# Linear attention, context cross-attention, pooling and a routed expert feed-forward

A Trainium2 kernel in raw Bass, and a series of changes to it. Each change is traced through the code, then its result is given.

The kernel handles the batch in pairs of sequences, one sequence in each half of the 128 partitions. A first loop computes linear attention, a second one cross-attends each pair to its context chunks, and later stages pool the result, route rows to experts and run the expert tiles. Each engine has its own program: the tensor engine (PE) writes PSUM, the scalar engine (ACT) and vector engine (DVE) copy PSUM out and do the arithmetic, Pool makes constants and elementwise products, and DMAs move the rows. Counting semaphores order everything across engines, and `link` makes the DVE wait for its own instruction. Loop bodies are written for integer and register indices, and `before` and `after` drop waits or steps at the ends.

## The inputs

The reference program's inputs, by name, type and shape:

~~~text
x: float32 [32, 56, 128]
ctx_1024: float32 [32, 1500, 128]
L0_attn_Wq: float32 [128, 128]
L0_attn_Wk: float32 [128, 128]
L0_attn_Wv: float32 [128, 128]
L0_attn_Wo: float32 [128, 128]
L0_attn_bo: float32 [128]
L0_attn_proj: float32 [16, 32, 8]
L0_xattn_w_sim: float32 [384]
L0_xattn_b_sim: float32 [1]
L0_xattn_W_qv: float32 [512, 128]
L0_xattn_b_qv: float32 [128]
L0_ffn_Wr1: float32 [128, 64]
L0_ffn_br1: float32 [64]
L0_ffn_ln_scale: float32 [64]
L0_ffn_ln_bias: float32 [64]
L0_ffn_Wr2: float32 [64, 8]
L0_ffn_br2: float32 [8]
L0_ffn_W1: float32 [8, 128, 1024]
L0_ffn_b1: float32 [8, 1024]
L0_ffn_W2: float32 [8, 512, 128]
L0_ffn_b2: float32 [8, 128]
~~~

## The kernel

This version passes the check below. Parts that the changes do not touch are left out, as marked.

~~~python
from contextlib import ExitStack
import concourse.bass as bass
from concourse import mybir
F32 = mybir.dt.float32
BF16 = mybir.dt.bfloat16
I32 = mybir.dt.int32
U32 = mybir.dt.uint32
ALU = mybir.AluOpType
ACT = mybir.ActivationFunctionType
AX = mybir.AxisListType
P = 128
HALF = 64
def tiles(eng, count, ring, body, head=4):
    turns = (count - head - ring) // ring
    for t in range(head):
        body(t, t % ring)
    if turns > 0:
        with eng.Fori(head, head + ring * (turns - 1) + 1, ring) as t0:
            for k in range(ring):
                body(t0 + k, (head + k) % ring)
    for t in range(head + ring * max(turns, 0), count):
        body(t, t % ring)
def before(t, n):
    return isinstance(t, int) and t < n
def after(t, n, count):
    return isinstance(t, int) and t + n >= count
def build(nc, a, out):
    B, T, D = a["x"].shape
    J = a["ctx_1024"].shape[1]
    H, DK, M = 16, 8, 32
    HM = H * M
    PAIRS = B // 2
    CH = 12
    JP = J // CH
    CG = 4
    NG = CH // CG
    W = CG * JP
    QT = 4
    QW = QT * P
    CR = 4
    E = a["L0_ffn_W1"].shape[0]
    R1 = D // 2
    F = a["L0_ffn_W2"].shape[1]
    FT = F // P
    NT = PAIRS * P
    FULL = B * T // P
    KT = 2 * B * T // P + E - 1
    assert (D, T, J, JP * CH) == (P, 56, 1500, J) and JP <= P and B * T % P == 0
    accd = [nc.dram_tensor(f"accumulated{i}", (NT, D), F32, kind="Internal").ap() for i in range(2)]
    x2d = nc.dram_tensor("x2_rows", (NT, D + E), F32, kind="Internal").ap()
    with ExitStack() as ctx:
        def sb(name, shape, dt=F32):
            return ctx.enter_context(nc.sbuf_tensor(name, shape, dt))
        def sem(name):
            return ctx.enter_context(nc.semaphore(name))
        PS = ctx.enter_context(nc.psum_tensor("PS", [P, 8, 512], F32))
        ident = sb("ident", [P, P])
        ones_bf = sb("ones_bf", [P, P], BF16)
        below = sb("below", [P, P], BF16)
        headmask = sb("headmask", [P, H])
        kvmask = sb("kvmask", [P, 4, 2, 4, DK + 1])
        iota = sb("iota", [P, P])
        iota1 = sb("iota1", [P, KT])
        iota_bf = sb("iota_bf", [P, P], BF16)
        line1 = sb("line1", [P, 1])
        real = sb("real", [P, 1])
        eps5 = sb("eps5", [P, 1])
        eps6 = sb("eps6", [P, 1])
        zero = sb("zero", [P, P])
        wqkvT = sb("wqkvT", [P, 3, P])
# ... lines 71 to 165 left out
        ekf = sb("ekf", [P, KT])
        eki = sb("eki", [P, KT], I32)
        which = wide[:, 0].rearrange("p t i -> p (t i)").bitcast(BF16).rearrange("p (n i) -> p n i", i=P)
        what = turned[:, 0:2 * PAIRS * KT].bitcast(BF16).rearrange("p (n c k) -> p n c k", n=2 * PAIRS, c=2)
        hits = mid[:, KT * E + E * FULL:KT * (E + 2 * PAIRS) + E * FULL].rearrange("p (n k) -> p n k", k=KT)
        hi1 = sb("hi1", [P, 2 * PAIRS])
        lo = sb("lo", [P, 2 * PAIRS])
        gates = sb("gates", [P, 2, PAIRS, E])
        w2s = arena[:, 0:E * FT * D].rearrange("p (e f d) -> p e f d", e=E, f=FT)
        w1t = arena[:, E * FT * D:E * FT * D + 4 * F].rearrange("p (u f) -> p u f", u=2)
        gidx = sb("gidx", [P, KT], U32)
        sidx = sb("sidx", [P, KT], U32)
        tmpk = sb("tmpk", [P, KT])
# ... lines 179 to 222 left out
        def over_tiles(v):
            return v[:, :].unsqueeze(1).broadcast_to([P, QT, R1])
        NC = 2 * PAIRS // 4
# ... lines 226 to 239 left out
        def experts(eng, first, count=1):
            return nc.values_load_multi_w_load_instructions(
                eki[0:1, bass.ds(first, count)], engines=[eng.engine], min_val=0, max_val=E - 1,
                skip_runtime_bounds_check_because="they are counted from 0 up and cut off at E - 1 when computed")[1]
        FIRST = [(projT[:, :], a["projT"]), (wqk[:, 0, :], a["L0_attn_Wq"]), (wqk[:, 1, :], a["L0_attn_Wk"])]
        CONSTS = [
# ... lines 246 to 248 left out
        LATE = [
# ... lines 250 to 261 left out
        ATTENTION_CONSTS = 12
        POOL_CONSTS = 22
        @block.sync
        def _(sp):
# ... lines 266 to 298 left out
            sp.dma_start(accd[1].rearrange("(p t) d -> p t d", t=PAIRS),
                         zero[:, :].unsqueeze(1).broadcast_to([P, PAIRS, D])).then_inc(d_zero, 16)
            with sp.Fori(CR, PAIRS - CR + 1, CR) as p0:
                for k in range(CR):
# ... lines 303 to 325 left out
        @block.gpsimd
        def _(pool):
            pool.memset(xT[:, :, :], 0.0).then_inc(pool_consts, 1)
            pool.memset(xn_in[:, :, :], 0.0).then_inc(pool_consts, 1)
            pool.memset(ident[:, :], 0.0).then_inc(pool_consts, 1)
            pool.memset(headmask[:, :], 1.0).then_inc(pool_consts, 1)
            pool.memset(kvmask[:, :, :, :, :].rearrange("p a b h c -> p (a b) h c"), 1.0).then_inc(pool_consts, 1)
            pool.memset(vv[:, :, :, :, :, :], 0.0).then_inc(pool_consts, 1)
            pool.memset(eps6[:, :], 1e-6).then_inc(pool_consts, 1)
            pool.wait_ge(pool_consts, 7)
            pool.affine_select(out=headmask[:, :], in_=headmask[:, :], compare_op=ALU.is_ge, fill=0.0, base=0,
                               pattern=[[-DK, H]], channel_multiplier=1).then_inc(pool_consts, 1)
            pool.affine_select(out=ident[:, :], in_=ident[:, :], compare_op=ALU.not_equal, fill=1.0, base=0,
                               pattern=[[-1, P]], channel_multiplier=1).then_inc(pool_consts, 1)
            pool.affine_select(out=kvmask[:, :, :, :, :].rearrange("p a b h c -> p (a b) h c"), in_=kvmask[:, :, :, :, :].rearrange("p a b h c -> p (a b) h c"), compare_op=ALU.is_ge, fill=0.0, base=0,
                               pattern=[[0, 8], [-M, 4], [0, DK + 1]], channel_multiplier=1).then_inc(pool_consts, 1)
            pool.wait_ge(pool_consts, 10)
            pool.affine_select(out=headmask[:, :], in_=headmask[:, :], compare_op=ALU.is_ge, fill=0.0, base=DK - 1,
                               pattern=[[DK, H]], channel_multiplier=-1).then_inc(pool_consts, 1)
            pool.affine_select(out=kvmask[:, :, :, :, :].rearrange("p a b h c -> p (a b) h c"), in_=kvmask[:, :, :, :, :].rearrange("p a b h c -> p (a b) h c"), compare_op=ALU.is_ge, fill=0.0,
                               base=M - 1, pattern=[[0, 8], [M, 4], [0, DK + 1]],
                               channel_multiplier=-1).then_inc(pool_consts, 1)
            pool.memset(wr2[:, :, :], 0.0).then_inc(pool_consts, 1)
            pool.memset(eps5[:, :], 1e-5).then_inc(pool_consts, 1)
            pool.memset(ba[:, :, :], 0.0).then_inc(pool_consts, 1)
            pool.memset(ones_bf[:, :], 1.0).then_inc(pool_consts, 1)
            pool.memset(below[:, :], 1.0).then_inc(pool_consts, 1)
            pool.memset(zero[:, :], 0.0).then_inc(pool_consts, 1)
            pool.iota(iota[:, :], [[1, P]], base=0, channel_multiplier=0,
                      allow_small_or_imprecise_dtypes=True).then_inc(pool_consts, 1)
            pool.iota(iota1[:, :], [[1, KT]], base=1, channel_multiplier=0,
                      allow_small_or_imprecise_dtypes=True).then_inc(pool_consts, 1)
            pool.iota(line1[:, :], [[0, 1]], base=1, channel_multiplier=1,
                      allow_small_or_imprecise_dtypes=True).then_inc(pool_consts, 1)
            pool.wait_ge(pool_consts, 21)
            pool.affine_select(out=below[:, :], in_=below[:, :], compare_op=ALU.is_ge, fill=0.0, base=-1,
                               pattern=[[1, P]], channel_multiplier=-1).then_inc(pool_consts, 1)
            pool.wait_ge(consts_loaded, 16 * len(CONSTS))
            def attention(t, k):
                x = k % 2
                pool.wait_ge(x_loaded[x], 16 * (t - x) + 32)
# ... lines 367 to 371 left out
            def key_epsilon(t, x):
                pool.wait_ge(a_exp, t + 1)
                pool.tensor_tensor(phi[:, x, HM:2 * HM], phi[:, x, HM:2 * HM], eps6[:, :].broadcast_to([P, HM]),
                                   ALU.add).then_inc(a_phi, 1)
            tiles(pool, PAIRS, 4, attention)
            key_epsilon(PAIRS - 1, 1)
            def products(p):
                pool.wait_ge(b_hqT, p + 1)
                pool.tensor_tensor(x3[:, p], xnT[:, p], hqT[:, p], ALU.mult).then_inc(h_x3, 1)
            def cross(p, k):
                pool.wait_ge(b_xn, p + 1)
                pool.tensor_copy(rows[:, p], xn[:, k % 2]).then_inc(b_rows, 1)
                pool.wait_ge(b_nm, p + 1)
                pool.wait_ge(b_rs, p + 1)
                pool.tensor_tensor(rm_all[:, bass.ds(p, 1)], rs[:, k % 2], nm[:, k % 2], ALU.subtract).then_inc(b_rm, 1)
                if not before(p, 1):
                    products(p - 1)
# ... lines 389 to 419 left out
            def copy_gather_index(k, u):
                if not before(k, 2):
                    pool.wait_ge(gathered[u], 8 * (k - u))
                pool.tensor_copy(gs[:, u], gidx[:, bass.ds(k, 1)]).then_inc(f_gs, 1)
# ... lines 424 to 429 left out
            LAG = 5
# ... lines 431 to 462 left out
            for q in range(PAIRS // QT):
                part = slice(q * QT, (q + 1) * QT)
                pool.wait_ge(o_in[q], 32)
                pool.tensor_tensor(x2[:, part], wide[:, 0, part], wide[:, 1, part], ALU.add).then_inc(o_sum, 1)
        @block.scalar
        def _(act):
            for i in range(2):
                act.wait_ge(composite, i + 1)
                act.activation(wfeat[:, i], psF[:, i * HM:(i + 1) * HM], ACT.Copy,
                               scale=float(DK) ** -0.5).then_inc(composite_sb, 1)
            act.wait_ge(pool_consts, ATTENTION_CONSTS)
            def features(t, k):
                act.wait_ge(a_sub, 2 * t + 2)
                act.activation(phi[:, k], phi[:, k], ACT.Exp).then_inc(a_exp, 1)
            def phT_copy(t, k):
                act.wait_ge(a_phT, t + 1)
                if not before(t, 2):
                    act.wait_ge(a_num, t - 1)
                act.activation(phT[:, k], psT, ACT.Identity, bias=eps6[:, :]).then_inc(a_phTs, 1)
            def mT_copy(t, k):
                act.wait_ge(a_mT, t + 1)
                if not before(t, 2):
                    act.wait_ge(a_wo, t - 1)
                act.activation(mgT[:, k], psW[:, 0:P], ACT.Copy).then_inc(a_mTs, 1)
            def attention(t, k):
                if not before(t, 3):
                    mT_copy(t - 3, 1 - k)
                act.wait_ge(a_qkv, t + 1)
                if not before(t, 2):
                    act.wait_ge(a_nrm, t - 1)
                act.activation(sq[:, k], psQ[:, 0:2 * P], ACT.Square, scale=float(2 * DK) ** -0.5).then_inc(a_sq, 1)
                if not before(t, 2):
                    act.wait_ge(a_kv, t - 1)
                for b in range(2):
                    rows = slice(b * HALF, (b + 1) * HALF)
                    act.activation(vv[rows, k, :, b, :, 0:DK],
                                   psQ[rows, 2 * P:3 * P].rearrange("p (g h d) -> p g h d", g=4, h=4),
                                   ACT.Copy).then_inc(a_v, 1)
                if not before(t, 1):
                    features(t - 1, 1 - k)
# ... lines 503 to 506 left out
            phT_copy(PAIRS - 1, 1)
            def ready_table(function):
                act.activation(spare[:, :], eps6[:, :], function)
            def deviations(n, first, end):
                act.wait_ge(ln_ag, n)
                act.activation(rstd[:, first:end], mv[:, first:end, 1], ACT.Sqrt, bias=eps5[:, :]).then_inc(ln_sd, 1)
            def turned_x(p):
                act.wait_ge(b_XT, p + 1)
                act.activation(xnT[:, p], psO, ACT.Copy).then_inc(b_xnT, 1)
            def turned_ctx(p, u, g):
                act.wait_ge(b_T, 6 * p + g + 1)
                if g == 0 and not before(p, 2):
                    act.wait_ge(b_S, NG * (p - 1))
                act.activation(cxT[:, u, g // 3, g % 3 * W:(g % 3 + 1) * W], psC[:, 0], ACT.Copy).then_inc(b_evA, 1)
            def hq_turned(p):
                act.wait_ge(b_HT, p + 1)
                act.activation(hqT[:, p], psO, ACT.Copy).then_inc(b_hqT, 1)
            def exponentials(p, u, g):
                if g == 0:
                    act.wait_ge(b_nm, p + 1)
                    if not before(p, 2):
                        act.wait_ge(b_sum, p - 1)
                if not before(p, 1):
                    act.wait_ge(b_ET, NG * (p - 1) + g + 1)
                act.activation(ex[:, g * W:(g + 1) * W], psS[:, g], ACT.Exp, bias=nm[:, u],
                               accum_out=s3[:, u, g:g + 1]).then_inc(b_exp, 1)
            def cross(p, k):
                u = k % 2
                exponentials(p, u, 1)
                if not before(p, 1):
                    hq_turned(p - 1)
                if not after(p, 2, PAIRS):
                    turned_ctx(p + 2, u, 0)
                if not after(p, 1, PAIRS):
                    turned_x(p + 1)
                exponentials(p, u, 2)
                act.wait_ge(b_ET, NG * p + 2)
                if not before(p, 1):
                    act.wait_ge(b_pv, p)
                act.activation(etT[0:JP, 1], psE[0:JP, 1].rearrange("p (c i) -> p c i", c=CG),
                               ACT.Copy).then_inc(b_etA, 1)
                if not after(p, 2, PAIRS):
                    turned_ctx(p + 2, u, 2)
                    turned_ctx(p + 2, u, 4)
                if not after(p, 1, PAIRS):
                    exponentials(p + 1, 1 - u, 0)
                act.wait_ge(b_pv, p + 1)
                act.wait_ge(b_rz, p + 1)
                if not before(p, 1):
                    act.wait_ge(b_HT, p)
                act.activation(hq[:, :], psO, ACT.Copy, scale=rz[:, u]).then_inc(b_hq, 1)
            mT_copy(PAIRS - 2, 0)
            act.wait_ge(pool_consts, POOL_CONSTS)
            turned_ctx(0, 0, 0)
            turned_ctx(0, 0, 2)
            mT_copy(PAIRS - 1, 1)
            turned_ctx(0, 0, 4)
            deviations(1, 0, PAIRS)
            turned_ctx(1, 1, 0)
            turned_x(0)
            ready_table(ACT.Exp)
            turned_ctx(1, 1, 2)
            turned_ctx(1, 1, 4)
            exponentials(0, 0, 0)
            for p in range(CR):
                cross(p, p)
            with act.Fori(CR, PAIRS - 2 * CR + 1, CR) as p0:
                for k in range(CR):
                    cross(p0 + k, k)
# ... lines 576 to 578 left out
            act.wait_ge(h_tr, 1)
            act.activation(rT[:, :, :], PS[0:PAIRS, 6, 0:P].rearrange("p (u i) -> p u i", u=2), ACT.Copy).then_inc(h_cp, 1)
            act.wait_ge(h_sub, 1)
            act.activation(ba[:, :, 0:T], rT[:, :, 0:T], ACT.Exp).then_inc(h_ex, 1)
            def deviations_z(q):
                part = slice(q * QT, (q + 1) * QT)
                act.wait_ge(ln_ag, q + 2)
                act.activation(rstd[:, part], mv[:, part, 1], ACT.Sqrt, bias=eps5[:, :]).then_inc(ln_sd, 1)
# ... lines 587 to 592 left out
            def x2_turned(q):
                act.wait_ge(d_T, q + 1)
                if q >= 2:
                    act.wait_ge(d_h, q - 1)
                act.activation(x2s[:, q % 2], PS[:, q, :], ACT.Copy).then_inc(d_cp, 1)
            def squares(q):
                part = slice(q * QT, (q + 1) * QT)
                act.wait_ge(r_hc, q + 1)
                act.activation(rt1[:, part], rt0[:, part], ACT.Square).then_inc(r_sq, 1)
            def deviations_h(q):
                part = slice(q * QT, (q + 1) * QT)
                act.wait_ge(r_vs, q + 1)
                act.activation(rstat[:, 1, part], rstat[:, 1, part], ACT.Sqrt, bias=eps6[:, :],
                               scale=1.0 / R1).then_inc(r_sd, 1)
            deviations_z(0)
            x2_rows(0)
# ... lines 609 to 632 left out
            for i in range(2):
                act.wait_ge(r_T, i + 1)
                act.activation(hrT[:, i * QT:(i + 1) * QT].rearrange("p q n -> p (q n)"), PS[:, i, :],
                               ACT.Copy).then_inc(r_Tc, 1)
            act.wait_ge(r_dif, 1)
            act.activation(pw[:, 1], pw[:, 0], ACT.Exp).then_inc(r_exp, 1)
            ready_table(ACT.Gelu_apprx_tanh)
            def rows_turned(k, u):
                act.wait_ge(f_X, k + 1)
                if not before(k, 2):
                    act.wait_ge(f_H1, k - 1)
                act.activation(xgT[:, u], psX[:, u], ACT.Copy).then_inc(f_xT, 1)
            def gate_weights(k, u, e):
                if not before(k, 2):
                    act.wait_ge(f_H2, k - 1)
                act.activation(w1t[:, u, F:2 * F], w1s[:, e, F:2 * F], ACT.Copy).then_inc(f_wA, 1)
            def gelus(k, u, e):
                act.wait_ge(f_H2, k + 1)
# ... lines 651 to 656 left out
            def expert_tile(k, u, last=False):
# ... lines 658 to 663 left out
                gelus(k, u, this)
            act.wait_ge(r_experts, 1)
            act.wait_ge(w1_loaded, 16 * E)
            act.wait_ge(b_pv, PAIRS)
# ... lines 668 to 682 left out
        def _(pe):
            pe.wait_ge(first_loaded, 16 * len(FIRST))
            pe.wait_ge(dve_consts, 5)
            for i in range(2):
                pe.matmul(psF[:, i * HM:(i + 1) * HM], wqk[:, i, :], pblk[:, :, :].rearrange("p h m -> p (h m)"),
                          start=True, stop=True).then_inc(composite, 1)
            pe.wait_ge(consts_loaded, 16 * len(CONSTS))
            pe.wait_ge(pool_consts, ATTENTION_CONSTS)
            def kv_and_turn(t, k):
                pe.wait_ge(a_exp, t + 1)
                if not before(t, 1):
                    pe.wait_ge(a_phTs, t)
                for g in range(4):
                    last = pe.transpose(psT[:, g * P:(g + 1) * P], phi[:, k, g * P:(g + 1) * P], ident[:, :])
                last.then_inc(a_phT, 1)
                pe.wait_ge(a_v, 2 * t + 2)
                pe.wait_ge(a_phi, t + 1)
                if not before(t, 1):
                    pe.wait_ge(a_kvm, t)
                for g in range(4):
                    last = pe.matmul(psKV[:, g].rearrange("p b c -> p (b c)"), phi[:, k, HM + g * P:HM + (g + 1) * P],
                                     vv[:, k, g].rearrange("p b h c -> p (b h c)"), start=True, stop=True)
                last.then_inc(a_kv, 1)
            def numerators(t, k):
                pe.wait_ge(a_phTs, t + 1)
                pe.wait_ge(a_kvm, t + 1)
                if not before(t, 1):
                    pe.wait_ge(a_mg, t)
                for g in range(4):
                    for b in range(2):
                        last = pe.matmul(psN[b * HALF:(b + 1) * HALF, g * 36:g * 36 + 36],
                                         phT[:, k, g * P + b * HALF:g * P + (b + 1) * HALF],
                                         kvs[:, k, g, b], start=True, stop=True)
                last.then_inc(a_num, 1)
            def turn_merged(t, k):
                pe.wait_ge(a_mg, t + 1)
                if not before(t, 1):
                    pe.wait_ge(a_res, t)
                pe.transpose(psW[:, 0:P], mg[:, k], ident[:, :]).then_inc(a_mT, 1)
            def out_projection(t, k):
                pe.wait_ge(a_mTs, t + 1)
                pe.matmul(psW[:, P:2 * P], mgT[:, k], woT[:, :], start=True, stop=True).then_inc(a_wo, 1)
            def attention(t, k):
# ... lines 726 to 728 left out
                    pe.wait_ge(a_v, 2 * t)
                pe.matmul(psQ[:, 0:3 * P], xT[:, k], wqkvT[:, :, :].rearrange("p a b -> p (a b)"),
                          start=True, stop=True).then_inc(a_qkv, 1)
                if not before(t, 3):
                    out_projection(t - 3, 1 - k)
                for i, done in enumerate((a_featQ, a_feat)):
                    if before(t, 1):
                        pe.wait_ge(composite_sb, i + 1)
                    else:
                        pe.wait_ge(a_sub, 2 * t - 1 + i)
                    pe.matmul(psF[:, i * HM:(i + 1) * HM], xT[:, k], wfeat[:, i, :], start=True,
                              stop=True).then_inc(done, 1)
                if not before(t, 2):
                    numerators(t - 2, k)
                if not before(t, 1):
# ... lines 744 to 746 left out
            def turn_x(p, u):
                pe.wait_ge(b_xn, p + 1)
                if not before(p, 2):
                    pe.wait_ge(b_hqT, p - 1)
                elif p == 1:
                    pe.wait_ge(b_xnT, 1)
                pe.transpose(psO, xn[:, u], ident[:, :]).then_inc(b_XT, 1)
            def turn_ctx(p, k, g):
                if g == 0:
                    pe.wait_ge(ctx_loaded[k], 16 * (p - k) + 64)
                if g >= 2 or not before(p, 1):
                    pe.wait_ge(b_evD if g % 2 else b_evA, 3 * p + g // 2)
                for c in range(CG):
                    last = pe.transpose(psC[:, g % 2, c * JP:(c + 1) * JP], cx[0:JP, k, g // 3, (g % 3) * CG + c],
                                        ident[0:JP, 0:JP])
                last.then_inc(b_T, 1)
            def turn_exp(p, g):
                pe.wait_ge(b_exp, NG * p + g + 1)
                if g == 2:
                    pe.wait_ge(b_etD, 2 * p + 1)
                elif not before(p, 1):
                    pe.wait_ge(b_etD, 2 * p) if g == 0 else pe.wait_ge(b_etA, p)
                for c in range(CG):
                    j = g * W + c * JP
                    last = pe.transpose(psE[0:JP, g % 2, c * P:(c + 1) * P], ex[:, j:j + JP], ident[:, :])
                last.then_inc(b_ET, 1)
            def values(p, k, g):
                if g == 1:
                    pe.wait_ge(b_etA, p + 1)
                else:
                    pe.wait_ge(b_etD, 2 * p + 1 + g // 2)
                for c in range(CG):
                    for b in range(2):
                        last = pe.matmul(psO[b * HALF:(b + 1) * HALF], etT[0:JP, g, c, b * HALF:(b + 1) * HALF],
                                         cx[0:JP, k, b, g * CG + c], start=(g == 0 and c == 0),
                                         stop=(g == NG - 1 and c == CG - 1), skip_group_check=True)
                if g == NG - 1:
                    last.then_inc(b_pv, 1)
            def turn_hq(p):
                pe.wait_ge(b_hq, p + 1)
                pe.transpose(psO, hq[:, :], ident[:, :]).then_inc(b_HT, 1)
            def similarities(p, u, g):
                if g == 0:
                    pe.wait_ge(b_xw, p + 1)
                    pe.wait_ge(b_evA, 3 * p + 3)
                    pe.wait_ge(b_evD, 3 * p + 3)
                if not before(p, 1):
                    pe.wait_ge(b_exp, NG * (p - 1) + g + 1)
                for b in range(2):
                    last = pe.matmul(psS[b * HALF:(b + 1) * HALF, g], xw[:, u, b * HALF:(b + 1) * HALF],
                                     cxT[:, u, b, g * W:(g + 1) * W], start=True, stop=True)
                last.then_inc(b_S, 1)
            def cross(p, k):
                u = k % 2
                def next_ctx(g):
                    if not after(p, 2, PAIRS):
                        turn_ctx(p + 2, (k + 2) % CR, g)
                def next_similarities(g):
                    if not after(p, 1, PAIRS):
                        similarities(p + 1, 1 - u, g)
                turn_exp(p, 0)
                if not before(p, 1):
                    turn_hq(p - 1)
                next_ctx(0)
                if not after(p, 1, PAIRS):
                    turn_x(p + 1, 1 - u)
                turn_exp(p, 1)
                next_ctx(1)
                if after(p, 1, PAIRS):
                    pe.wait_ge(b_hqT, p)
                else:
                    pe.wait_ge(b_xnT, p + 2)
                values(p, k, 0)
                next_similarities(0)
                turn_exp(p, 2)
                next_ctx(2)
                next_similarities(1)
                values(p, k, 1)
                next_ctx(3)
                next_similarities(2)
                next_ctx(4)
                values(p, k, 2)
                next_ctx(5)
            tiles(pe, PAIRS, 2, attention)
            out_projection(PAIRS - 3, 1)
            numerators(PAIRS - 2, 0)
            kv_and_turn(PAIRS - 1, 1)
            pe.wait_ge(a_sub, 2 * PAIRS)
            turn_ctx(0, 0, 0)
            turn_merged(PAIRS - 2, 0)
# ... lines 837 to 839 left out
            numerators(PAIRS - 1, 1)
            turn_ctx(0, 0, 3)
            turn_merged(PAIRS - 1, 1)
            turn_ctx(0, 0, 4)
            out_projection(PAIRS - 1, 1)
            turn_ctx(0, 0, 5)
            for g in range(2):
                turn_ctx(1, 1, g)
            pe.wait_ge(a_res, PAIRS)
            pe.wait_ge(a_sq, PAIRS)
            turn_x(0, 0)
            for g in range(NG):
                similarities(0, 0, g)
                turn_ctx(1, 1, g + 2)
            turn_ctx(1, 1, 5)
            for p in range(CR):
                cross(p, p)
            with pe.Fori(CR, PAIRS - 2 * CR + 1, CR) as p0:
                for k in range(CR):
                    cross(p0 + k, k)
            for p in range(PAIRS - CR, PAIRS):
                cross(p, p % CR)
            turn_hq(PAIRS - 1)
            pe.wait_ge(b_rm, PAIRS)
            pe.wait_ge(b_etA, PAIRS)
            pe.transpose(PS[0:PAIRS, 6, 0:P], rm_all[:, :], ident[:, :]).then_inc(h_tr, 1)
            def product(q, parts):
                part = slice(q * QT, (q + 1) * QT)
                for i, x in parts:
# ... lines 869 to 871 left out
            def heads(q):
                for t in range(q * QT, (q + 1) * QT):
                    last = pe.matmul(PS[:, 4 + q, t % QT * 2:t % QT * 2 + 2], rows[:, t], wcol[:, t], start=True, stop=True)
                last.then_inc(h_head, 1)
            def with_heads(q):
                pe.wait_ge(h_x4, q + 1)
                product(q, [(3, x4)]).then_inc(c_mm, 1)
# ... lines 879 to 897 left out
            pe.transpose(PS[:, 6, 0:PAIRS], ba[:, :, :].rearrange("p u i -> p (u i)"),
                         ident[0:PAIRS, 0:PAIRS]).then_inc(h_wT, 1)
            product(1, [(0, xnT)])
            pe.wait_ge(h_wcol, 1)
# ... lines 902 to 989 left out
        def _(dve):
            steps = [0]
            def link(ins):
                steps[0] += 1
                ins.then_inc(chain, 1)
                dve.wait_ge(chain, steps[0])
# ... lines 996 to 1019 left out
            def residual(t, k):
                dve.wait_ge(a_wo, t + 1)
                dve.wait_ge(a_xb, t + 1)
                dve.tensor_tensor(res[:, t], psW[:, P:2 * P], xb[:, k], ALU.add).then_inc(a_res, 1)
                dve.wait_ge(a_res, t + 1)
                dve.bn_stats(st[:, t], res[:, t]).then_inc(a_st, 1)
# ... lines 1026 to 1052 left out
            def moments(first, end):
                for t in range(first, end):
                    last = dve.bn_aggr(mv[:, t], st[:, t])
                return last
            def inverse_deviations(n, first, end):
                dve.wait_ge(ln_sd, n)
                link(dve.reciprocal(rstd[:, first:end], rstd[:, first:end]))
            def norm1(p, u):
                if not before(p, 2):
                    dve.wait_ge(b_XT, p - 1)
                    dve.wait_ge(b_rows, p - 1)
                dve.tensor_scalar(xn[:, u], res[:, p], mv[:, p, 0:1], rstd[:, bass.ds(p, 1)], ALU.subtract,
                                  ALU.mult).then_inc(b_xn, 1)
            def row_term(p, u):
                dve.wait_ge(b_xn, p + 1)
                if not before(p, 2):
                    dve.wait_ge(b_rm, p - 1)
                if not before(p, 1):
                    dve.wait_ge(b_rs, p)
                dve.scalar_tensor_tensor(out=tmpr[:, :], in0=xn[:, u], scalar=1.0, in1=w1_b[:, :], op0=ALU.mult,
                                         op1=ALU.mult, accum_out=rs[:, u]).then_inc(b_rs, 1)
            def similarity_weights(p, u):
                dve.wait_ge(b_xnT, p + 1)
                if not before(p, 2):
                    dve.wait_ge(b_S, NG * (p - 1))
                dve.tensor_scalar(xw[:, u], xnT[:, p], wsim[:, 2:3], wsim[:, 1:2], ALU.mult, ALU.add).then_inc(b_xw, 1)
            def turned_ctx(p, u, g):
                dve.wait_ge(b_T, 6 * p + g + 1)
                if g == 1 and not before(p, 2):
                    dve.wait_ge(b_S, NG * (p - 1))
                dve.tensor_copy(cxT[:, u, g // 3, g % 3 * W:(g % 3 + 1) * W], psC[:, 1]).then_inc(b_evD, 1)
            def maxima(p, g):
                dve.wait_ge(b_S, NG * p + g + 1)
                if g == 0 and not before(p, 1):
                    dve.wait_ge(b_nm, p)
                dve.tensor_reduce(m3[:, g:g + 1], psS[:, g], AX.X, ALU.max).then_inc(b_mx, 1)
            def row_maxima(p, u):
                dve.wait_ge(b_mx, NG * p + NG)
                if not before(p, 2):
                    dve.wait_ge(b_rm, p - 1)
                    dve.wait_ge(b_exp, NG * (p - 1))
                dve.tensor_reduce(nm[:, u], m3[:, :], AX.X, ALU.max, negate=True).then_inc(b_nm, 1)
            def turned_exp(p, g):
                dve.wait_ge(b_ET, NG * p + g + 1)
                if g == 0 and not before(p, 1):
                    dve.wait_ge(b_pv, p)
                dve.tensor_copy(etT[0:JP, g], psE[0:JP, 0].rearrange("p (c i) -> p c i", c=CG)).then_inc(b_etD, 1)
            def cross(p, k):
                u = k % 2
                turned_exp(p, 0)
                if not after(p, 1, PAIRS):
                    similarity_weights(p + 1, 1 - u)
                if not after(p, 2, PAIRS):
                    norm1(p + 2, u)
                    row_term(p + 2, u)
                    turned_ctx(p + 2, u, 1)
                if not after(p, 1, PAIRS):
                    maxima(p + 1, 0)
                dve.wait_ge(b_exp, NG * p + NG)
                if not before(p, 1):
                    dve.wait_ge(b_rz, p)
                dve.tensor_reduce(s1[:, :], s3[:, u], AX.X, ALU.add).then_inc(b_sum, 1)
                turned_exp(p, 2)
                dve.wait_ge(b_sum, p + 1)
                if not before(p, 2):
                    dve.wait_ge(b_hq, p - 1)
                dve.reciprocal(rz[:, u], s1[:, :]).then_inc(b_rz, 1)
                if not after(p, 1, PAIRS):
                    maxima(p + 1, 1)
                if not after(p, 2, PAIRS):
                    turned_ctx(p + 2, u, 3)
                if not after(p, 1, PAIRS):
                    maxima(p + 1, 2)
                    row_maxima(p + 1, 1 - u)
                if not after(p, 2, PAIRS):
                    turned_ctx(p + 2, u, 5)
# ... lines 1129 to 1135 left out
            turned_ctx(0, 0, 1)
            merged(PAIRS - 1, 1)
            turned_ctx(0, 0, 3)
            residual(PAIRS - 1, 3)
            dve.wait_ge(a_st, PAIRS)
            moments(PAIRS - 2, PAIRS).then_inc(ln_ag, 1)
            turned_ctx(0, 0, 5)
            inverse_deviations(1, 0, PAIRS)
            norm1(0, 0)
            dve.wait_ge(late_loaded, 16 * len(LATE))
            similarity_weights(0, 0)
            turned_ctx(1, 1, 1)
            row_term(0, 0)
            maxima(0, 0)
            maxima(0, 1)
            norm1(1, 1)
            row_term(1, 1)
            maxima(0, 2)
            row_maxima(0, 0)
            turned_ctx(1, 1, 3)
            turned_ctx(1, 1, 5)
            for p in range(CR):
                cross(p, p)
            with dve.Fori(CR, PAIRS - 2 * CR + 1, CR) as p0:
                for k in range(CR):
                    cross(p0 + k, k)
            for p in range(PAIRS - CR, PAIRS):
                cross(p, p % CR)
            link(dve.tensor_reduce(halves[:, :], ident[:, :].rearrange("p (b i) -> p b i", b=2), AX.X, ALU.add))
            dve.wait_ge(h_cp, 1)
            rows = rT[:, :, 0:T]
            link(dve.tensor_scalar(rows, rows, bsim[:, :], None, ALU.add))
            link(dve.tensor_reduce(bmx[:, :, :], rows, AX.X, ALU.max))
            dve.tensor_tensor(rows, rows, bmx[:, :, :].broadcast_to([PAIRS, 2, T]), ALU.subtract).then_inc(h_sub, 1)
            dve.wait_ge(h_ex, 1)
            link(dve.tensor_reduce(bmx[:, :, :], ba[:, :, 0:T], AX.X, ALU.add))
# ... lines 1172 to 1175 left out
            dve.tensor_tensor(wcol[:, :, :], PS[:, 6, 0:PAIRS].unsqueeze(2).broadcast_to([P, PAIRS, 2]),
                              halves[:, :].unsqueeze(1).broadcast_to([P, PAIRS, 2]), ALU.mult).then_inc(h_wcol, 1)
            def keep_heads(q):
                dve.wait_ge(h_head, q + 1)
                dve.tensor_copy(hcb[:, 2 * q * QT:2 * (q + 1) * QT], PS[:, 4 + q, 0:2 * QT]).then_inc(h_hcb, 1)
# ... lines 1181 to 1198 left out
            def over_units(v):
                return v.unsqueeze(2).broadcast_to([P, QT, R1])
# ... lines 1201 to 1209 left out
            def variance(q):
                part = slice(q * QT, (q + 1) * QT)
                dve.wait_ge(r_sq, q + 1)
                dve.tensor_reduce(rstat[:, 1, part], rt1[:, part], AX.X, ALU.add).then_inc(r_vs, 1)
            def normed(q):
                part = slice(q * QT, (q + 1) * QT)
# ... lines 1216 to 1247 left out
            dve.wait_ge(r_nrm, PAIRS // QT)
            link(dve.tensor_tensor(part, part, over_tiles(lns_b), ALU.mult))
            dve.tensor_tensor(part, part, over_tiles(lnb_b), ALU.add).then_inc(r_lnD, 1)
            id_real = ident[:, :].rearrange("p (b i) -> p b i", b=2)[:, :, 0:T]
            link(dve.tensor_reduce(real[:, :], id_real, AX.XY, ALU.add))
            link(dve.tensor_scalar(pad[:, :], real[:, :], -float(P), float(P), ALU.mult, ALU.add))
            dve.tensor_copy(iota_bf[:, :], iota[:, :])
            link(dve.tensor_scalar(several[:, :], iota[:, 0:FULL], float(P), None, ALU.mult))
            link(dve.tensor_tensor(earlier[:, :, :], iota[:, 0:E].unsqueeze(2).broadcast_to([P, E, E]),
                                   iota1[:, 0:E].unsqueeze(1).broadcast_to([P, E, E]), ALU.is_ge))
            link(dve.tensor_scalar(earlier[:, :, :], earlier[:, :, :], float(P), None, ALU.mult))
            def logits(i):
                part = slice(i * PAIRS // 2, (i + 1) * PAIRS // 2)
# ... lines 1261 to 1266 left out
            def places(i):
                for t in range(i * PAIRS // 2, (i + 1) * PAIRS // 2):
                    last = dve.max_index(topi[:, t], top[:, t], lg[:, t])
                return last
# ... lines 1271 to 1302 left out
            link(dve.tensor_tensor(sel[:, :, :, :], oh[:, :, :, :], slot[:, :, :].unsqueeze(1).broadcast_to([P, 2, PAIRS, E]),
                                   ALU.mult))
            with nc.allow_low_precision(reason="one whole number and zeros"):
                link(dve.tensor_reduce(slu[:, 0], sel[:, :, :, :].rearrange("p a t e -> p (a t) e"), AX.X, ALU.add))
            dve.tensor_scalar(slu[:, 1], slu[:, 0], P - 1, None, ALU.bitwise_and)
            link(dve.tensor_scalar(slu[:, 2], slu[:, 0], 7, None, ALU.logical_shift_right))
            dve.tensor_copy(lo[:, :], slu[:, 1])
            link(dve.tensor_scalar(hi1[:, :], slu[:, 2], 1.0, real[:, :], ALU.add, ALU.mult))
            for c in range(4):
                part = slice(c * NC, (c + 1) * NC)
                dve.tensor_tensor(hits[:, part], hi1[:, part].unsqueeze(2).broadcast_to([P, NC, KT]),
                                  iota1[:, :].unsqueeze(1).broadcast_to([P, NC, KT]), ALU.is_equal).then_inc(r_hits, 1)
                for n in range(c * NC, (c + 1) * NC):
                    last = dve.tensor_scalar(which[:, n], iota_bf[:, :], lo[:, n:n + 1], None, ALU.is_equal)
                last.then_inc(r_which, 1)
            link(dve.scalar_tensor_tensor(out=last_tile[:, :], in0=base[:, 0], scalar=1.0 / P, in1=tiles_e[:, :],
                                          op0=ALU.mult, op1=ALU.add))
            link(dve.tensor_tensor(late_tile, iota[:, 0:KT].unsqueeze(2).broadcast_to([P, KT, E]),
                                   last_tile[:, :].unsqueeze(1).broadcast_to([P, KT, E]), ALU.is_ge))
            dve.wait_ge(r_table, 1)
            table = PS[:, 7, 0:2 * KT].rearrange("p (c k) -> p c k", c=2)
            link(dve.tensor_scalar(tokk[:, :], table[:, 0], -1.0, float(PAIRS), ALU.add, ALU.mult))
            link(dve.tensor_tensor(tokk[:, :], tokk[:, :], table[:, 1], ALU.add))
            dve.tensor_scalar(gidx[:, :], tokk[:, :], 0.0, None, ALU.max).then_inc(r_index, 1)
            link(dve.tensor_reduce(ekf[:, :], late_tile, AX.X, ALU.add))
            dve.tensor_scalar(eki[:, :], ekf[:, :], float(E - 1), None, ALU.min).then_inc(r_experts, 1)
            link(dve.tensor_scalar(tmpk[:, :], table[:, 0], 0.0, float(2 * NT), ALU.is_equal, ALU.mult))
            dve.tensor_tensor(sidx[:, :], tokk[:, :], tmpk[:, :], ALU.add).then_inc(r_index, 1)
            def weights(k, u, e):
                if not before(k, 2):
                    dve.wait_ge(f_H1, k - 1)
                dve.tensor_copy(w1t[:, u, 0:F], w1s[:, e, 0:F]).then_inc(f_wD, 1)
# ... lines 1335 to 1345 left out
            def result(k, u, e):
# ... lines 1347 to 1351 left out
                if not before(k, 2):
                    dve.wait_ge(added[u], 8 * (k - u))
                dve.tensor_scalar(ys[:, u], yb[:, u], gk[:, bass.ds(k * E + e, 1)], None, ALU.mult).then_inc(f_ys, 1)
            def keep_gates(k, u):
                dve.wait_ge(gathered[u], 8 * (k - u) + 16)
                dve.tensor_copy(gk[:, bass.ds(k * E, E)], xg[:, u, D:]).then_inc(f_gk, 1)
            def expert_tile(k, u, last=False):
# ... lines 1359 to 1365 left out
                gated(k, u, e[-1] if last else e[-2])
            dve.wait_ge(r_experts, 1)
            dve.wait_ge(w2_loaded, 16 * E)
            dve.wait_ge(w1_loaded, 16 * E)
# ... lines 1370 to 1396 left out
def kernel(**inputs):
# ... lines 1398 to 1401 left out
    B, T, D = given["x"].shape
# ... lines 1403 to 1414 left out
    for n, v in given.items():
        v = np.ascontiguousarray(v)
        arrays["in_" + n] = v
        aps[n] = nc.dram_tensor("in_" + n, v.shape, mybir.dt.from_np(v.dtype), kind="ExternalInput").ap()
    out = nc.dram_tensor("out_0", (B, T, D), mybir.dt.float32, kind="ExternalOutput").ap()
# ... lines 1420 to 1422 left out
~~~

## The check

Each version is built for the chip and then run in the instruction-level simulator with its race detector on. The run must end, and the outputs must be finite and agree with the reference within bounds. A version can fail by a data race (a PSUM bank conflict among them), a semaphore race, a deadlock, NaN or inf, wrong values, a read of memory that it has not written, or a refusal by the build. The simulator fills memory that was never written with NaN and refuses most reads of bytes that still belong to an earlier tile.

## Change 1, to the kernel above

~~~diff
--- before.py
+++ after.py
@@ -1312,20 +1312,19 @@
                 part = slice(c * NC, (c + 1) * NC)
                 dve.tensor_tensor(hits[:, part], hi1[:, part].unsqueeze(2).broadcast_to([P, NC, KT]),
                                   iota1[:, :].unsqueeze(1).broadcast_to([P, NC, KT]), ALU.is_equal).then_inc(r_hits, 1)
-                for n in range(c * NC, (c + 1) * NC):
-                    last = dve.tensor_scalar(which[:, n], iota_bf[:, :], lo[:, n:n + 1], None, ALU.is_equal)
-                last.then_inc(r_which, 1)
+                dve.tensor_tensor(which[:, part], slu[:, 1, part].unsqueeze(2).broadcast_to([P, NC, P]),
+                                  iota[:, :].unsqueeze(1).broadcast_to([P, NC, P]), ALU.is_equal).then_inc(r_which, 1)
             link(dve.scalar_tensor_tensor(out=last_tile[:, :], in0=base[:, 0], scalar=1.0 / P, in1=tiles_e[:, :],
                                           op0=ALU.mult, op1=ALU.add))
             link(dve.tensor_tensor(late_tile, iota[:, 0:KT].unsqueeze(2).broadcast_to([P, KT, E]),
                                    last_tile[:, :].unsqueeze(1).broadcast_to([P, KT, E]), ALU.is_ge))
+            link(dve.tensor_reduce(ekf[:, :], late_tile, AX.X, ALU.add))
+            dve.tensor_scalar(eki[:, :], ekf[:, :], float(E - 1), None, ALU.min).then_inc(r_experts, 1)
             dve.wait_ge(r_table, 1)
             table = PS[:, 7, 0:2 * KT].rearrange("p (c k) -> p c k", c=2)
             link(dve.tensor_scalar(tokk[:, :], table[:, 0], -1.0, float(PAIRS), ALU.add, ALU.mult))
             link(dve.tensor_tensor(tokk[:, :], tokk[:, :], table[:, 1], ALU.add))
             dve.tensor_scalar(gidx[:, :], tokk[:, :], 0.0, None, ALU.max).then_inc(r_index, 1)
-            link(dve.tensor_reduce(ekf[:, :], late_tile, AX.X, ALU.add))
-            dve.tensor_scalar(eki[:, :], ekf[:, :], float(E - 1), None, ALU.min).then_inc(r_experts, 1)
             link(dve.tensor_scalar(tmpk[:, :], table[:, 0], 0.0, float(2 * NT), ALU.is_equal, ALU.mult))
             dve.tensor_tensor(sidx[:, :], tokk[:, :], tmpk[:, :], ALU.add).then_inc(r_index, 1)
             def weights(k, u, e):
~~~

The per-column `tensor_scalar` compares that fill `which` become one broadcast `tensor_tensor` per chunk over `slu[:, 1]` and `iota`, and the `ekf` and `eki` computation moves ahead of the wait on `r_table`. Two things are to be checked: whether `slu[:, 1]` is complete and compares with `iota` as `lo` did with `iota_bf`, and whether every waiter on `r_experts` needs only `eki`.

`slu[:, 1]` comes from one `tensor_scalar` with `ALU.bitwise_and` and `P - 1`, so it holds whole numbers 0 to 127. Behind it run the linked writes of `slu[:, 2]` and `hi1`, each waited for, and the `hits` compare; only then does the new compare read `slu[:, 1]`. The Trainium skill's page "VectorE: DVE Perf Modes" states that a semaphore or one intervening DVE op removes a stale same-engine read, and that integers become fp32 exactly below 2^24. `lo` was a copy of these numbers and `iota_bf` a bf16 copy of 0 to 127, which eight significant bits hold exactly, so every equality is unchanged. `r_which` still gains 1 per chunk.

`eki` depends on `ekf`, and `ekf` on `late_tile`, whose compare is linked just above; `table`, `tokk` and `gidx` do not enter. `experts` loads only `eki`. ACT's wait on `r_experts` is followed by its own waits on `w1_loaded` and `b_pv`, and `rows_turned` waits for `f_X`. The DVE's wait stands behind `sidx`. `r_index` keeps its order, `gidx` then `sidx`, both behind `r_table`.

Verdict: it passes the check.

Result: the version passed the check.

## Change 2, to the kernel above

~~~diff
--- before.py
+++ after.py
@@ -357,7 +357,7 @@
                       allow_small_or_imprecise_dtypes=True).then_inc(pool_consts, 1)
             pool.iota(line1[:, :], [[0, 1]], base=1, channel_multiplier=1,
                       allow_small_or_imprecise_dtypes=True).then_inc(pool_consts, 1)
-            pool.wait_ge(pool_consts, 21)
+            pool.wait_ge(pool_consts, 22)
             pool.affine_select(out=below[:, :], in_=below[:, :], compare_op=ALU.is_ge, fill=0.0, base=-1,
                                pattern=[[1, P]], channel_multiplier=-1).then_inc(pool_consts, 1)
             pool.wait_ge(consts_loaded, 16 * len(CONSTS))
~~~

The Pool engine's wait on `pool_consts` in front of the `affine_select` on `below` asks for 22 in place of 21. Two things are to be checked: whether the instructions ahead of that wait raise `pool_consts` to the count it asks for, and whether the `memset` of `below` has finished before `affine_select` reads it.

Ahead of the changed line every Pool instruction adds 1 to `pool_consts`. Seven `memset` instructions, `xT` to `eps6`, give 7. Three `affine_select` give 10. The second `affine_select` on `headmask` and on `kvmask` give 12. Six more `memset`, `wr2` to `zero`, give 18, and three `iota` give 21. The 22nd increment belongs to the `affine_select` on `below` itself, which stands behind `pool.wait_ge(pool_consts, 22)`. No other engine's printed code adds to this semaphore.

The `memset` of `below` is the 17th increment, so at a count of 21 it has finished. The data is ready for `affine_select`, but the count is one short of what the wait demands.

Pool therefore waits for its own next instruction. Behind that lies `key_epsilon`, the only printed source of `a_phi`. ACT and PE pass their `ATTENTION_CONSTS` waits at 12, but PE's `kv_and_turn` stops at `pe.wait_ge(a_phi, t + 1)` with 1 demanded and 0 present. Nothing left on any engine can raise `pool_consts`.

Verdict: it deadlocks.

Result: the version deadlocked.

~~~text
DeadlockException: Deadlock detected!
simulate(): machine quiescent with 23 timeline(s) still parked — deadlock:
  Core 0: PL waits for an instruction of its own.
  The program has branches, so an instruction said to be still to come may never run.
  Core 0: PL is stuck at I-378 (TensorScalarAffineSelect, kernel.py:361): pool_consts (Sem103) is 21 and must be >= 22. PL I-378 (TensorScalarAffineSelect, kernel.py:361) would add 1, but PL is stuck at it.
  Core 0: PE is stuck at I-2105 (Matmult, kernel.py:703): a_phi (Sem138) is 0 and must be >= 1. PL I-385 (TensorTensor, kernel.py:374) would add 1, but comes 4 instructions after I-378, where PL is stuck; 11 more instructions would add to it.
[cut]
~~~

## Change 3, on top of change 1

~~~diff
--- before.py
+++ after.py
@@ -466,10 +466,9 @@
                 pool.tensor_tensor(x2[:, part], wide[:, 0, part], wide[:, 1, part], ALU.add).then_inc(o_sum, 1)
         @block.scalar
         def _(act):
-            for i in range(2):
-                act.wait_ge(composite, i + 1)
-                act.activation(wfeat[:, i], psF[:, i * HM:(i + 1) * HM], ACT.Copy,
-                               scale=float(DK) ** -0.5).then_inc(composite_sb, 1)
+            act.wait_ge(composite, 2)
+            act.activation(wfeat[:, :, :], psF.rearrange("p (a b) -> p a b", a=2), ACT.Copy,
+                           scale=float(DK) ** -0.5).then_inc(composite_sb, 1)
             act.wait_ge(pool_consts, ATTENTION_CONSTS)
             def features(t, k):
                 act.wait_ge(a_sub, 2 * t + 2)
@@ -532,13 +531,13 @@
                                accum_out=s3[:, u, g:g + 1]).then_inc(b_exp, 1)
             def cross(p, k):
                 u = k % 2
-                exponentials(p, u, 1)
                 if not before(p, 1):
                     hq_turned(p - 1)
+                exponentials(p, u, 1)
+                if not after(p, 1, PAIRS):
+                    turned_x(p + 1)
                 if not after(p, 2, PAIRS):
                     turned_ctx(p + 2, u, 0)
-                if not after(p, 1, PAIRS):
-                    turned_x(p + 1)
                 exponentials(p, u, 2)
                 act.wait_ge(b_ET, NG * p + 2)
                 if not before(p, 1):
@@ -562,11 +561,10 @@
             mT_copy(PAIRS - 1, 1)
             turned_ctx(0, 0, 4)
             deviations(1, 0, PAIRS)
-            turned_ctx(1, 1, 0)
+            ready_table(ACT.Exp)
             turned_x(0)
-            ready_table(ACT.Exp)
-            turned_ctx(1, 1, 2)
-            turned_ctx(1, 1, 4)
+            for g in range(0, 6, 2):
+                turned_ctx(1, 1, g)
             exponentials(0, 0, 0)
             for p in range(CR):
                 cross(p, p)
@@ -686,6 +684,7 @@
             for i in range(2):
                 pe.matmul(psF[:, i * HM:(i + 1) * HM], wqk[:, i, :], pblk[:, :, :].rearrange("p h m -> p (h m)"),
                           start=True, stop=True).then_inc(composite, 1)
+            pe.wait_ge(composite_sb, 1)
             pe.wait_ge(consts_loaded, 16 * len(CONSTS))
             pe.wait_ge(pool_consts, ATTENTION_CONSTS)
             def kv_and_turn(t, k):
@@ -732,9 +731,7 @@
                 if not before(t, 3):
                     out_projection(t - 3, 1 - k)
                 for i, done in enumerate((a_featQ, a_feat)):
-                    if before(t, 1):
-                        pe.wait_ge(composite_sb, i + 1)
-                    else:
+                    if not before(t, 1):
                         pe.wait_ge(a_sub, 2 * t - 1 + i)
                     pe.matmul(psF[:, i * HM:(i + 1) * HM], xT[:, k], wfeat[:, i, :], start=True,
                               stop=True).then_inc(done, 1)
@@ -805,18 +802,16 @@
                     if not after(p, 1, PAIRS):
                         similarities(p + 1, 1 - u, g)
                 turn_exp(p, 0)
-                if not before(p, 1):
-                    turn_hq(p - 1)
-                next_ctx(0)
                 if not after(p, 1, PAIRS):
                     turn_x(p + 1, 1 - u)
+                next_ctx(0)
                 turn_exp(p, 1)
-                next_ctx(1)
                 if after(p, 1, PAIRS):
                     pe.wait_ge(b_hqT, p)
                 else:
                     pe.wait_ge(b_xnT, p + 2)
                 values(p, k, 0)
+                next_ctx(1)
                 next_similarities(0)
                 turn_exp(p, 2)
                 next_ctx(2)
@@ -827,6 +822,7 @@
                 next_ctx(4)
                 values(p, k, 2)
                 next_ctx(5)
+                turn_hq(p)
             tiles(pe, PAIRS, 2, attention)
             out_projection(PAIRS - 3, 1)
             numerators(PAIRS - 2, 0)
@@ -843,15 +839,14 @@
             turn_ctx(0, 0, 4)
             out_projection(PAIRS - 1, 1)
             turn_ctx(0, 0, 5)
-            for g in range(2):
-                turn_ctx(1, 1, g)
             pe.wait_ge(a_res, PAIRS)
             pe.wait_ge(a_sq, PAIRS)
             turn_x(0, 0)
             for g in range(NG):
+                turn_ctx(1, 1, g)
                 similarities(0, 0, g)
-                turn_ctx(1, 1, g + 2)
-            turn_ctx(1, 1, 5)
+            for g in range(NG, 6):
+                turn_ctx(1, 1, g)
             for p in range(CR):
                 cross(p, p)
             with pe.Fori(CR, PAIRS - 2 * CR + 1, CR) as p0:
@@ -859,7 +854,6 @@
                     cross(p0 + k, k)
             for p in range(PAIRS - CR, PAIRS):
                 cross(p, p % CR)
-            turn_hq(PAIRS - 1)
             pe.wait_ge(b_rm, PAIRS)
             pe.wait_ge(b_etA, PAIRS)
             pe.transpose(PS[0:PAIRS, 6, 0:P], rm_all[:, :], ident[:, :]).then_inc(h_tr, 1)
@@ -1139,14 +1133,14 @@
             residual(PAIRS - 1, 3)
             dve.wait_ge(a_st, PAIRS)
             moments(PAIRS - 2, PAIRS).then_inc(ln_ag, 1)
-            turned_ctx(0, 0, 5)
             inverse_deviations(1, 0, PAIRS)
             norm1(0, 0)
+            turned_ctx(0, 0, 5)
             dve.wait_ge(late_loaded, 16 * len(LATE))
             similarity_weights(0, 0)
-            turned_ctx(1, 1, 1)
             row_term(0, 0)
             maxima(0, 0)
+            turned_ctx(1, 1, 1)
             maxima(0, 1)
             norm1(1, 1)
             row_term(1, 1)
@@ -1251,7 +1245,6 @@
             id_real = ident[:, :].rearrange("p (b i) -> p b i", b=2)[:, :, 0:T]
             link(dve.tensor_reduce(real[:, :], id_real, AX.XY, ALU.add))
             link(dve.tensor_scalar(pad[:, :], real[:, :], -float(P), float(P), ALU.mult, ALU.add))
-            dve.tensor_copy(iota_bf[:, :], iota[:, :])
             link(dve.tensor_scalar(several[:, :], iota[:, 0:FULL], float(P), None, ALU.mult))
             link(dve.tensor_tensor(earlier[:, :, :], iota[:, 0:E].unsqueeze(2).broadcast_to([P, E, E]),
                                    iota1[:, 0:E].unsqueeze(1).broadcast_to([P, E, E]), ALU.is_ge))
@@ -1306,7 +1299,6 @@
                 link(dve.tensor_reduce(slu[:, 0], sel[:, :, :, :].rearrange("p a t e -> p (a t) e"), AX.X, ALU.add))
             dve.tensor_scalar(slu[:, 1], slu[:, 0], P - 1, None, ALU.bitwise_and)
             link(dve.tensor_scalar(slu[:, 2], slu[:, 0], 7, None, ALU.logical_shift_right))
-            dve.tensor_copy(lo[:, :], slu[:, 1])
             link(dve.tensor_scalar(hi1[:, :], slu[:, 2], 1.0, real[:, :], ALU.add, ALU.mult))
             for c in range(4):
                 part = slice(c * NC, (c + 1) * NC)
~~~

The copies into `wfeat` are merged, the context, `turn_x` and `turn_hq` steps are reordered across three engines, and the writes of `iota_bf` and `lo` are dropped. Two things are to be checked: whether each write of `psO` follows the last read of its earlier contents without a cycle of waits, and whether one `composite_sb` increment covers both halves of `wfeat` and the reuse of `psF`.

PE writes `psO` in `turn_x`, `values` and `turn_hq`; in the printed code only ACT reads it. `turn_hq(p)`, now last in `cross`, waits for `b_hq` at p + 1, raised by ACT's read of the values. The next `turn_x(p + 2)` waits for `b_hqT` at p + 1, raised by `hq_turned(p)`; `turn_x(1)` waits for `b_xnT` at 1. `values` waits for `b_xnT` at p + 2, or in the last pair for `b_hqT` at p. Before its `b_hq` copy, ACT needs from PE, directly or through the DVE, `turn_hq(p - 1)`, the `turn_exp` steps, chunks 0 to 4, `turn_x(p + 1)`, the similarities and `values`, all ahead of `turn_hq(p)`, so no cycle closes. Chunks keep their order 0 to 5, so `b_T` still matches. Before the loop, `similarities(0, 0, 0)` waits for `b_xw` at 1 and `b_evD` at 3; the DVE's `similarity_weights(0, 0)` and `turned_ctx(0, 0, 5)` need from PE `turn_x(0, 0)` and chunk 5 of pair 0, both issued earlier. The moved `turned_ctx(1, 1, 1)` is first needed by chunk 3 of pair 1, which waits for `b_evD` at 4 and stands behind all three similarities.

The single copy waits for `composite` at 2, so both matmuls are done. PE's wait for `composite_sb` at 1 precedes every `attention` call: both halves of `wfeat` are written and `psF` is read out before its first reuse. Later reuse waits for `a_sub`.

`iota_bf` and `lo` have no printed reader left, since the `which` compare uses `slu[:, 1]` and `iota`.

Verdict: it passes the check.

Result: the version passed the check.

## Change 4, on top of change 3

~~~diff
--- before.py
+++ after.py
@@ -61,7 +61,6 @@
         kvmask = sb("kvmask", [P, 4, 2, 4, DK + 1])
         iota = sb("iota", [P, P])
         iota1 = sb("iota1", [P, KT])
-        iota_bf = sb("iota_bf", [P, P], BF16)
         line1 = sb("line1", [P, 1])
         real = sb("real", [P, 1])
         eps5 = sb("eps5", [P, 1])
@@ -169,7 +168,6 @@
         what = turned[:, 0:2 * PAIRS * KT].bitcast(BF16).rearrange("p (n c k) -> p n c k", n=2 * PAIRS, c=2)
         hits = mid[:, KT * E + E * FULL:KT * (E + 2 * PAIRS) + E * FULL].rearrange("p (n k) -> p n k", k=KT)
         hi1 = sb("hi1", [P, 2 * PAIRS])
-        lo = sb("lo", [P, 2 * PAIRS])
         gates = sb("gates", [P, 2, PAIRS, E])
         w2s = arena[:, 0:E * FT * D].rearrange("p (e f d) -> p e f d", e=E, f=FT)
         w1t = arena[:, E * FT * D:E * FT * D + 4 * F].rearrange("p (u f) -> p u f", u=2)
@@ -1155,7 +1153,6 @@
                     cross(p0 + k, k)
             for p in range(PAIRS - CR, PAIRS):
                 cross(p, p % CR)
-            link(dve.tensor_reduce(halves[:, :], ident[:, :].rearrange("p (b i) -> p b i", b=2), AX.X, ALU.add))
             dve.wait_ge(h_cp, 1)
             rows = rT[:, :, 0:T]
             link(dve.tensor_scalar(rows, rows, bsim[:, :], None, ALU.add))
~~~

The allocations of `iota_bf` and `lo` are deleted, and so is the linked `tensor_reduce` of `ident` into `halves`. Two things are to be checked: whether no remaining instruction names `iota_bf` or `lo`, and whether `halves` holds written values when the product into `wcol` reads it.

The `which` compare of the version it starts from reads `slu[:, 1]` and `iota`, and the copies into `iota_bf` and `lo` are already gone. After their `sb(...)` lines are deleted, no printed line names either buffer, so this part takes no operand away.

`halves` had one printed write: the deleted `tensor_reduce` over `ident` viewed as two blocks of 64 columns. It left 1 in column 0 for partitions 0 to 63 and 1 in column 1 for partitions 64 to 127. None of the printed Pool `memset` instructions covers `halves`. Its reader remains: the product into `wcol` multiplies `PS[:, 6, 0:PAIRS]` by `halves[:, :].unsqueeze(1).broadcast_to([P, PAIRS, 2])`.

Dropping one `link` does not upset `chain`, because `steps[0]` counts only the calls made, so the DVE goes on through `h_cp`, `h_sub` and `h_ex` to that product. There it reads all of `halves` before anything has written it. The unwritten values would scale `wcol`, and `heads` would multiply `rows` by `wcol`.

Verdict: it reads memory that it has not written, or goes out of bounds.

Result: the version read memory that it had not written, or went out of bounds.

~~~text
RuntimeError: Attempt to read data for sbuf tensor halves (id: 78) accessed memory that's uninitialized
~~~

## Change 5, on top of change 3

~~~diff
--- before.py
+++ after.py
@@ -61,7 +61,6 @@
         kvmask = sb("kvmask", [P, 4, 2, 4, DK + 1])
         iota = sb("iota", [P, P])
         iota1 = sb("iota1", [P, KT])
-        iota_bf = sb("iota_bf", [P, P], BF16)
         line1 = sb("line1", [P, 1])
         real = sb("real", [P, 1])
         eps5 = sb("eps5", [P, 1])
@@ -169,7 +168,6 @@
         what = turned[:, 0:2 * PAIRS * KT].bitcast(BF16).rearrange("p (n c k) -> p n c k", n=2 * PAIRS, c=2)
         hits = mid[:, KT * E + E * FULL:KT * (E + 2 * PAIRS) + E * FULL].rearrange("p (n k) -> p n k", k=KT)
         hi1 = sb("hi1", [P, 2 * PAIRS])
-        lo = sb("lo", [P, 2 * PAIRS])
         gates = sb("gates", [P, 2, PAIRS, E])
         w2s = arena[:, 0:E * FT * D].rearrange("p (e f d) -> p e f d", e=E, f=FT)
         w1t = arena[:, E * FT * D:E * FT * D + 4 * F].rearrange("p (u f) -> p u f", u=2)
@@ -811,7 +809,6 @@
                 else:
                     pe.wait_ge(b_xnT, p + 2)
                 values(p, k, 0)
-                next_ctx(1)
                 next_similarities(0)
                 turn_exp(p, 2)
                 next_ctx(2)
@@ -822,7 +819,6 @@
                 next_ctx(4)
                 values(p, k, 2)
                 next_ctx(5)
-                turn_hq(p)
             tiles(pe, PAIRS, 2, attention)
             out_projection(PAIRS - 3, 1)
             numerators(PAIRS - 2, 0)
~~~

The allocations of `iota_bf` and `lo` are deleted, and the tensor engine's `cross` no longer calls `next_ctx(1)` or `turn_hq(p)`. Two things are to be checked: whether `b_T` reaches each count that `turned_ctx` waits for with the matching chunk in `psC`, and whether `b_HT` reaches the counts that `hq_turned` and `cross` on the scalar engine wait for.

Pairs 0 and 1 bring `b_T` to 12. In `cross(0, 0)`, PE now turns chunks 0, 2, 3, 4 and 5 of pair 2, reaching 17. DVE's `turned_ctx(2, 0, 1)` waits for 14, which chunk 2 supplies; it copies `psC[:, 1]`, still holding chunk 5 of pair 1. That is a wrong value, but it stops nothing. `turned_ctx(2, 0, 5)` asks 18 and parks; the next increment would be chunk 0 of pair 3.

`b_HT` is raised only in `turn_hq`. The version it starts from calls that only at the end of `cross`, and this call is deleted, so `b_HT` stays 0. ACT finishes `cross` for pair 0, enters pair 1 and stops in `hq_turned(0)` at `act.wait_ge(b_HT, p + 1)`, which asks 1.

PE reaches `turn_x(2, 0)` in pair 1 and waits for `b_hqT` at 1, which only that ACT step raises. Pool's `products(0)` waits for the same count. PE never reaches chunk 0 of pair 3, so DVE stays at 17 of 18. The halt precedes any comparison of the stale chunk.

Verdict: it deadlocks.

Result: the version deadlocked.

~~~text
DeadlockException: Deadlock detected!
simulate(): machine quiescent with 14 timeline(s) still parked — deadlock:
  The program has branches, so an instruction said to be still to come may never run.
  Core 0: ACT is stuck at I-1087 (Activation, kernel.py:520): b_HT (Sem152) is 0 and must be >= 1. Nothing found on this core adds to it.
  Core 0: PL is stuck at I-475 (TensorTensor, kernel.py:378): b_hqT (Sem153) is 0 and must be >= 1. ACT I-1087 (Activation, kernel.py:520) would add 1, but ACT is stuck at it; 11 more instructions would add to it.
  Core 0: SP is stuck at I-6280 (FusedRegOps, just before kernel.py:282): b_pv (Sem150) is 1 and must be >= 2. PE I-2642 (Matmult, kernel.py:775) would add 1, but comes 60 instruct
~~~
